# A change to a kernel

A Trainium2 kernel in raw Bass. Each change is traced through the code before it is run; then its result is given, and at the end why.

## The inputs

From the reference program:

~~~python
kernel_name = 'mk_xattn_ffn_d2_seqx_r4_8f4743'
~~~

The reference program's inputs, by name, type and shape:

~~~text
x: float32 [4, 1024, 256]
ctx_1024: float32 [4, 77, 256]
mask_BxSxS2_ik0: int32 [4, 1024, 77]
L0_xattn_Wq: float32 [256, 256]
L0_xattn_bq: float32 [256]
L0_xattn_Wk: float32 [256, 256]
L0_xattn_bk: float32 [256]
L0_xattn_Wv: float32 [256, 256]
L0_xattn_bv: float32 [256]
L0_xattn_Wo: float32 [256, 256]
L0_xattn_bo: float32 [256]
L0_ffn_W1: float32 [256, 1024]
L0_ffn_b1: float32 [1024]
L0_ffn_quantum_phases: float32 [1024]
L0_ffn_quantum_weights_real: float32 [1024]
L0_ffn_quantum_weights_imag: float32 [1024]
L0_ffn_W2: float32 [1024, 256]
L0_ffn_b2: float32 [256]
L1_xattn_W_kv: float32 [256, 512]
L1_xattn_b_kv: float32 [512]
L1_xattn_W_q: float32 [256, 256]
L1_xattn_b_q: float32 [256]
L1_xattn_W_o: float32 [256, 256]
L1_xattn_b_o: float32 [256]
L1_ffn_w_gate: float32 [704, 256]
L1_ffn_w_up: float32 [704, 256]
L1_ffn_w_down: float32 [256, 704]
~~~

## The kernel

This version passes the check below. Parts that the changes do not touch are left out, as marked.

~~~python
from contextlib import ExitStack
import concourse.bass as bass
from concourse import mybir
P = 128
ALU = mybir.AluOpType
ACT = mybir.ActivationFunctionType
AX = mybir.AxisListType
# ... lines 8 to 13 stand in the diff
KC = D // P
R = S // P
T = B * R
HK = H * KV
NCH = -(-HK // P)
HKP = NCH * P
CH = [c * P // KV for c in range(NCH)]
NJ = 3
VW = HD + 1
QB = 16
NF1 = -(-FF1 // P)
# ... lines 25 to 30 left out
GU_COLS = 2 * NF1 * D
W4_COLS = GU_COLS + KC * NF1 * P
W4_PIECES = 8
PIECE = W4_COLS // W4_PIECES
PB = PIECE // QB
C_BQ, C_BK, C_BV, C_B1, C_TH, C_WR, C_WI, C_END = 0, 4, 8, 12, 20, 28, 36, 44
def valid(t, n=T):
    return not isinstance(t, int) or 0 <= t < n
def wait(eng, sem, count):
    if not isinstance(count, int) or count > 0:
        eng.wait_ge(sem, count)
# ... lines 42 to 52 left out
def build(nc, x_in, ctx_in, mask_in, att0_in, att1_in, w1_in, w2_in, w4_in, cols_in, rows_in,
          blockmask_in, headmask_in, ident_in, out):
    with ExitStack() as ctx:
        def sb(name, shape, dt=F32):
            return ctx.enter_context(nc.sbuf_tensor(name, shape, dt))
        def sem(name):
            return ctx.enter_context(nc.semaphore(name))
        x = sb("x", [P, T, D])
        ident = sb("ident", [P, P])
        identb = sb("identb", [P, P], BF16)
        keyident = sb("keyident", [KV, 6 * KV], BF16)
        cols = sb("cols", [P, C_END])
        rows = sb("rows", [P, 3, D])
        blockmask = sb("blockmask", [P, NCH * NJ])
        headmask = sb("headmask", [P, 8])
        ctxc = sb("ctxc", [P, KC, B, 3 * KV])
        kT = sb("kT", [P, KC, B * KV])
        wat = [sb(f"wat{l}", [P, KC, 4 * D + HD]) for l in range(2)]
        kblk = sb("kblk", [P, B, KC, 8 * KV])
        vblk = sb("vblk", [P, B, NCH * NJ * VW])
# ... lines 73 to 86 stand in the diff
        in_x0, in_x, in_w1, in_mask, in_ffn, in_w4 = (
            sem(n) for n in ("in_x0", "in_x", "in_w1", "in_mask", "in_ffn", "in_w4"))
        w4_max, w4_scale, w4_inv, w4_scaled, w4_val, w4_exp, w4_pow, w4_sum, w4_round, w4_done = (
# ... lines 90 to 106 stand in the diff
            for k in range(KC):
                mm = nc.tensor.matmul(self.psK[h][:, 0:B * KV], wat[:, k, D + h * P:D + (h + 1) * P],
                                      ctxc[:, k, :, 0:KV], start=(k == 0), stop=(k == KC - 1))
            mm.then_inc(self.k_mm, 1)
        for k in range(KC):
            mm = nc.tensor.matmul(self.psB[:, 0:D],
                                  cols[:, C_BV + 2 * l + k:C_BV + 2 * l + k + 1].broadcast_to([P, P]),
                                  wat[:, k, 2 * D:3 * D], start=(k == 0), stop=(k == KC - 1))
        mm.then_inc(self.bias_mm, 1)
        for b in range(B):
            if b >= 2:
                pe.wait_ge(self.vblk_done, b - 1)
            for c in range(NCH):
                off, v0 = (c * P) % KV, 3 * D + CH[c] * HD
                for k in range(KC):
                    mm = nc.tensor.matmul(self.psV[b % 2][:, c * NJ * HD:(c + 1) * NJ * HD],
                                          ctxc[:, k, b, off:off + P], wat[:, k, v0:v0 + NJ * HD],
                                          start=(k == 0), stop=(k == KC - 1))
            mm.then_inc(self.v_mm, 1)
    def on_scalar(self, act):
        for h in range(KC):
            act.wait_ge(self.k_mm, h + 1)
            self.nc.scalar.activation(self.g["kT"][:, h, :], self.psK[h][:, 0:B * KV], ACT.Identity,
                                      bias=self.g["cols"][:, C_BK + 2 * self.l + h:C_BK + 2 * self.l + h + 1]
# ... lines 131 to 133 left out
        ve.tensor_tensor(self.g["kblk"][:, b, h, :].rearrange("p (n k) -> p n k", n=8),
                         self.g["kT"][:, h, b * KV:(b + 1) * KV].unsqueeze(1).broadcast_to([P, 8, KV]),
                         self.g["headmask"][:, :].unsqueeze(2).broadcast_to([P, 8, KV]),
                         ALU.mult).then_inc(self.kblk_done, 1)
# ... lines 138 to 140 left out
    def on_vector(self, dve):
# ... lines 142 to 149 left out
        for b in range(B):
# ... lines 151 to 154 left out
            nc.vector.tensor_tensor(vb[:, :, 0:HD],
                                    self.psV[b % 2][:, 0:NCH * NJ * HD].rearrange("p (n w) -> p n w", w=HD),
                                    g["blockmask"][:, :].unsqueeze(2).broadcast_to([P, NCH * NJ, HD]),
                                    ALU.mult).then_inc(self.vblk_done, 1)
def first_blocks(nc, sem, g):
    x, ident, identb, keyident, cols, wat = (g[n] for n in ("x", "ident", "identb", "keyident", "cols", "wat"))
    expo, coef, thb = g["expo"], g["coef"], g["thb"]
    with ExitStack() as ctx:
        def ps(name, shape, dt=F32):
            return ctx.enter_context(nc.psum_tensor(name, shape, dt))
        ang = ctx.enter_context(nc.sbuf_tensor("ang", [P, 4, 16], F32))
        blocks = ContextBlocks(nc, sem, g, 0, [ps(f"psK{h}", [P, 512]) for h in range(KC)],
                               [ps(f"psV{n}", [P, 512]) for n in range(2)], ps("psB", [P, 512]))
        in_const, in_ctx, in_w0, ang_link, ang_ready, sin_ready = (
            sem(n) for n in ("in_const", "in_ctx", "in_w0", "ang_link", "ang_ready", "sin_ready"))
        with nc.Block() as block:
            @block.sync
            def _(sp):
                ctx_in = g["ctx_in"].rearrange("(k p) (b n) -> k p b n", p=P, b=B)
                for rep in range(3):
                    for k in range(KC):
                        sp.dma_start(g["ctxc"][:, k, :, rep * KV:(rep + 1) * KV], ctx_in[k]).then_inc(in_ctx, 16)
                sp.dma_start(wat[0][:], g["att0_in"].rearrange("(k p) n -> p k n", p=P)).then_inc(in_w0, 16)
                xv = g["x_in"].rearrange("b (p r) d -> b p r d", r=R)
                sp.dma_start(x[:, 0:R, :], xv[0]).then_inc(g["in_x0"], 16)
# ... lines 180 to 187 stand in the diff
                                 g["mask_in"][b].rearrange("(p r) k -> p (r k)", r=R)).then_inc(g["in_mask"], 16)
                sp.dma_start(wat[1][:], g["att1_in"].rearrange("(k p) n -> p k n", p=P)).then_inc(g["in_w1"], 16)
            @block.tensor
            def _(pe):
                pe.wait_ge(in_ctx, 16 * 6)
                pe.wait_ge(in_const, 16 * 5)
                pe.wait_ge(in_w0, 16)
                blocks.on_tensor(pe)
            @block.scalar
            def _(act):
                for dst, src in ((cols, "cols_in"), (g["headmask"], "headmask_in"), (g["rows"], "rows_in"),
                                 (g["blockmask"], "blockmask_in"), (ident, "ident_in")):
                    act.dma_start(dst[:], g[src]).then_inc(in_const, 16)
# ... lines 201 to 205 left out
            def _(pool):
                nc.gpsimd.memset(expo[:, 0:1], -0.5)
                nc.gpsimd.memset(expo[:, 1:2], 1e-5)
                pool.wait_ge(in_const, 16 * 5)
                nc.gpsimd.tensor_copy(identb[:], ident[:])
# ... lines 211 to 214 left out
            def _(dve):
# ... lines 216 to 235 left out
                link(nc.vector.tensor_tensor(cs, ang[:, 3, 8:16], cols[:, C_WR:C_WR + 8], ALU.mult))
                link(nc.vector.tensor_tensor(sn, ang[:, 3, 0:8], cols[:, C_WI:C_WI + 8], ALU.mult))
                link(nc.vector.tensor_tensor(sn, sn, cs, ALU.add))
                link(nc.vector.scalar_tensor_tensor(coef[:], sn, 0.1, cols[:, C_WI:C_WI + 8], ALU.mult, ALU.mult))
                blocks.on_vector(dve)
def w4_scales(nc, dve, g, n):
    piece = g["w4"][:, n * PIECE:(n + 1) * PIECE].rearrange("p (b q) -> p b q", q=QB)
    sc, inv, neg = (g["w4scale"][:, j, n, :] for j in range(3))
    nc.vector.tensor_reduce(sc, piece, AX.X, ALU.max, apply_absolute_value=True).then_inc(g["w4_max"], 1)
    dve.wait_ge(g["w4_max"], n + 1)
    nc.vector.tensor_scalar(sc, sc, 1.0 / 6.0, 1e-12, ALU.mult, ALU.max).then_inc(g["w4_scale"], 1)
    dve.wait_ge(g["w4_scale"], n + 1)
    nc.vector.reciprocal(inv, sc).then_inc(g["w4_inv"], 1)
    nc.vector.tensor_scalar(neg, sc, -1.0, None, ALU.mult)
    dve.wait_ge(g["w4_inv"], n + 1)
    nc.vector.tensor_scalar(inv, inv, 1.0 - 2.0 ** -22, None, ALU.mult).then_inc(g["w4_scaled"], 1)
def w4_scale_up(nc, pool, g, n):
    piece = g["w4"][:, n * PIECE:(n + 1) * PIECE].rearrange("p (b q) -> p b q", q=QB)
    pool.wait_ge(g["w4_scaled"], n + 1)
# ... lines 255 to 270 stand in the diff
    nc.gpsimd.tensor_tensor(piece, w, piece, ALU.subtract).then_inc(g["w4_round"], 1)
    pool.wait_ge(g["w4_round"], n + 1)
    piece = piece.rearrange("p (b q) -> p b q", q=QB)
# ... lines 274 to 287 stand in the diff
        for m in range(2):
            for k in range(KC):
# ... lines 290 to 299 stand in the diff
                pe.wait_ge(g["in_w1"], 16)
                blocks.on_tensor(pe)
                for b in range(B):
                    if b >= 2:
                        pe.wait_ge(mb_done, b - 1)
                    for r in range(R):
                        t = b * R + r
                        mm = nc.tensor.transpose(psM[b % 2][:, r * P:(r + 1) * P], mb[:, t * KV:(t + 1) * KV],
                                                 identb[:])
                    mm.then_inc(mb_mm, 1)
                pe.wait_ge(blocks.kT_ready, KC)
                pe.wait_ge(blocks.bias_done, 1)
# ... lines 312 to 317 stand in the diff
            @block.scalar
            def _(act):
                blocks.on_scalar(act)
                for b in range(B):
                    act.wait_ge(mb_mm, b + 1)
# ... lines 323 to 335 stand in the diff
    wat, kblk, vblk = g["wat"][l], g["kblk"], g["vblk"]
    scale = float(HD) ** -0.5
    ROW = 2 * l
    with ExitStack() as ctx:
        def sb(name, shape, dt=F32):
            return ctx.enter_context(nc.sbuf_tensor(f"a{l}_{name}", shape, dt))
        def ps(name, shape, dt=F32):
            return ctx.enter_context(nc.psum_tensor(f"a{l}_{name}", shape, dt))
        def sm(name):
            return sem(f"a{l}_{name}")
        st = sb("st", [P, 2, 6])
        mv = sb("mv", [P, 2, 2])
        rstd = sb("rstd", [P, 2, 1])
        xhat = sb("xhat", [P, 2, D])
        xTs = sb("xTs", [P, 2, KC * P])
# ... lines 351 to 355 left out
        on = sb("on", [P, 2, D])
# ... lines 357 to 361 left out
        psY = ps("psY", [P, 512])
        pad_set, st_set, mv_ready, ve_set, rstd_ready, xhat_ready, bias_added = (sm(n) for n in (
            "pad_set", "st_set", "mv_ready", "ve_set", "rstd_ready", "xhat_ready", "bias_added"))
        xT_mm, xT_copied, q_mm, q_copied, score_mm, mx_set, shifted_ready, prob_mm, prob_ready = (sm(n) for n in (
            "xT_mm", "xT_copied", "q_mm", "q_copied", "score_mm", "mx_set", "shifted_ready", "prob_mm", "prob_ready"))
        pv_mm, rden_set, on_ready, oT_mm, oT_copied, y_mm, x_done = (sm(n) for n in (
            "pv_mm", "rden_set", "on_ready", "oT_mm", "oT_copied", "y_mm", "x_done"))
        FIRST, LAST, LOOP_FROM, LOOP_TO = -3, T + 2, 5, T - 3
# ... lines 370 to 558 left out
def ffn_sine(nc, sem, g):
    x, ident, cols, rows, expo = (g[n] for n in ("x", "ident", "cols", "rows", "expo"))
    w1, w2, coef, thb = g["w1"], g["w2"], g["coef"], g["thb"]
    G = 4
    NG = T // G
    NF = FF0 // P
    N = G * P
    AHEAD = 3
    with ExitStack() as ctx:
        def sb(name, shape, dt=F32):
            return ctx.enter_context(nc.sbuf_tensor(f"s_{name}", shape, dt))
        def ps(name, shape, dt=F32):
            return ctx.enter_context(nc.psum_tensor(f"s_{name}", shape, dt))
        def sm(name):
            return sem(f"s_{name}")
        st = sb("st", [P, G, 6])
        mv = sb("mv", [P, G, 2])
        rstd = sb("rstd", [P, G, 1])
        xhat = sb("xhat", [P, G, D])
        xTs = sb("xTs", [P, 2, KC, N])
# ... lines 579 to 582 left out
        hid = sb("hid", [P, 4, N])
        psH = [ps(f"psH{n}", [P, N]) for n in range(4)]
        psY = [ps(f"psY{n}", [P, 2, D]) for n in range(2)]
        psX = [ps(f"psX{n}", [P, G, P]) for n in range(KC)]
        st_set, mv_ready, ve_set, rstd_ready, xhat_ready, bias_added, xT_mm, xT_copied = (sm(n) for n in (
            "st_set", "mv_ready", "ve_set", "rstd_ready", "xhat_ready", "bias_added", "xT_mm", "xT_copied"))
        h_mm, arg_ready, turn_set, turns_set, red_set, red_ready, sine_ready, pre_ready, hid_ready = (
            sm(n) for n in ("h_mm", "arg_ready", "turn_set", "turns_set", "red_set", "red_ready", "sine_ready",
                            "pre_ready", "hid_ready"))
        hid_used, x_done = sm("hid_used"), sm("x_done")
        FIRST, LAST, LOOP_FROM, LOOP_TO = -1, NG + 1, 1, NG - 1
        def at(s, f):
            return s + f // NF, f % NF
        with nc.Block() as block:
            @block.vector
            def _(dve):
                def residual(s):
                    wait(dve, hid_used, NF * (s + 1))
                    wait(dve, bias_added, G * (s + 1))
                    for b in range(2):
                        xs = x[:, bass.ds(s * G + 2 * b, 2), :]
                        nc.vector.tensor_tensor(xs, xs, psY[b][:], ALU.add).then_inc(x_done, 1)
                def normalise(s, q):
                    t = s * G + q
                    wait(dve, rstd_ready, t + 1)
                    wait(dve, xT_mm, s)
                    nc.vector.tensor_scalar(xhat[:, q, :], x[:, t, :], mv[:, q, 0:1], rstd[:, q, :],
                                            ALU.subtract, ALU.mult).then_inc(xhat_ready, 1)
                def step(s, u):
# ... lines 612 to 623 stand in the diff
                            wait(dve, sine_ready, n + 1)
                            wait(dve, hid_ready, n - 1)
                            nc.vector.scalar_tensor_tensor(pre[:, f1 % 2, :], sine[:, f1 % 2, :],
                                                           coef[:, f1:f1 + 1], psH[f1 % 4][:], ALU.mult, ALU.add
                                                           ).then_inc(pre_ready, 1)
                        if f < 2 and valid(s + 1, NG):
                            for q in (2 * f, 2 * f + 1):
                                nc.vector.bn_stats(st[:, q, :], x[:, (s + 1) * G + q, :]).then_inc(st_set, 1)
                            wait(dve, st_set, (s + 1) * G + 2 * f + 2)
                        s2, f2 = at(s, f + AHEAD)
                        if valid(s2, NG):
# ... lines 635 to 637 left out
                            nc.vector.tensor_scalar(k, a, 1.0 / TWO_PI, MAGIC, ALU.mult, ALU.add
                                                    ).then_inc(turn_set, 1)
                            wait(dve, turn_set, n + 1)
                            nc.vector.tensor_scalar(k, k, MAGIC, -TWO_PI, ALU.subtract, ALU.mult
                                                    ).then_inc(turns_set, 1)
                            wait(dve, turns_set, n + 1)
                            nc.vector.tensor_tensor(a, a, k, ALU.add).then_inc(red_set, 1)
                            wait(dve, red_set, n + 1)
                            nc.vector.tensor_scalar(a, a, PI_IN, -PI_IN, ALU.min, ALU.max).then_inc(red_ready, 1)
                        if valid(s + 1, NG):
                            if f < 2:
                                for q in (2 * f, 2 * f + 1):
                                    nc.vector.bn_aggr(mv[:, q, :], st[:, q, :]).then_inc(mv_ready, 1)
# ... lines 651 to 653 left out
                run_steps(dve, step, FIRST, LAST, LOOP_FROM, LOOP_TO)
            @block.gpsimd
            def _(pool):
                def step(s, u):
                    if valid(s + 1, NG):
                        for q in range(G):
                            t = (s + 1) * G + q
                            wait(pool, mv_ready, t + 1)
                            nc.gpsimd.tensor_tensor(rstd[:, q, :], mv[:, q, 1:2], expo[:, 1:2], ALU.add).then_inc(ve_set, 1)
                            wait(pool, ve_set, t + 1)
                            nc.gpsimd.tensor_tensor(rstd[:, q, :], rstd[:, q, :], expo[:, 0:1], ALU.pow
                                                    ).then_inc(rstd_ready, 1)
                        for q in range(G):
                            t = (s + 1) * G + q
# ... lines 668 to 681 stand in the diff
                def step(s, u):
                    for f in range(NF):
                        if valid(s, NG):
                            n = NF * s + f
                            wait(act, pre_ready, n + 1)
                            wait(act, hid_used, n - 3)
                            nc.scalar.activation(hid[:, f % 4, :], pre[:, f % 2, :], ACT.Relu,
                                                 bias=cols[:, C_B1 + f:C_B1 + f + 1]).then_inc(hid_ready, 1)
                        s1, f1 = at(s, f + 1)
                        if valid(s1, NG):
# ... lines 692 to 696 left out
                        if f == 4 and valid(s + 1, NG):
                            wait(act, xT_mm, s + 2)
                            for k in range(KC):
                                last = nc.scalar.copy(xTs[:, 1 - u, k, :], psX[k][:].rearrange("p q n -> p (q n)"))
                            last.then_inc(xT_copied, 1)
                        s2, f2 = at(s, f + AHEAD)
                        if valid(s2, NG):
# ... lines 704 to 710 left out
            def _(pe):
                pe.wait_ge(g["in_ffn"], 32)
                def step(s, u):
                    for f in range(NF):
                        s2, f2 = at(s, f + AHEAD)
                        if valid(s2, NG):
                            n = NF * s2 + f2
                            if f2 == 0:
                                wait(pe, xT_copied, s2 + 1)
                            wait(pe, pre_ready, n - 3)
                            for k in range(KC):
                                mm = nc.tensor.matmul(psH[f2 % 4][:], w1[:, k, f2 * P:(f2 + 1) * P],
                                                      xTs[:, u if f + AHEAD < NF else 1 - u, k, :],
                                                      start=(k == 0), stop=(k == KC - 1))
                            mm.then_inc(h_mm, 1)
                        if valid(s, NG):
                            wait(pe, hid_ready, NF * s + f + 1)
                            for q in range(G):
                                if f == 0 and q % 2 == 0:
                                    wait(pe, x_done, 2 * (s - 1) + q // 2 + 1)
                                mm = nc.tensor.matmul(psY[q // 2][:, q % 2, :], hid[:, f % 4, q * P:(q + 1) * P],
                                                      w2[:, f, :], start=(f == 0 and q % 2 == 0),
                                                      stop=(f == NF - 1), skip_group_check=True)
                            mm.then_inc(hid_used, 1)
                        if f == 3 and valid(s + 1, NG):
                            wait(pe, xhat_ready, G * (s + 2))
                            for k in range(KC):
                                for q in range(G):
                                    mm = nc.tensor.transpose(psX[k][:, q, :], xhat[:, q, k * P:(k + 1) * P], ident[:])
# ... lines 740 to 746 stand in the diff
    with ExitStack() as ctx:
        def sb(name, shape, dt=F32):
            return ctx.enter_context(nc.sbuf_tensor(f"f_{name}", shape, dt))
        def ps(name, shape, dt=F32):
            return ctx.enter_context(nc.psum_tensor(f"f_{name}", shape, dt))
        def sm(name):
            return sem(f"f_{name}")
# ... lines 754 to 784 stand in the diff
            return ap.unsqueeze(2).broadcast_to([P, n, QB])
# ... lines 786 to 841 stand in the diff
                        wait(dve, quant["h"]["val_ready"], i - 1)
                        nc.vector.tensor_tensor(hid[:, u, :].rearrange("p (m n) -> p m n", m=2),
# ... lines 844 to 850 stand in the diff
            @block.gpsimd
            def _(pool):
                def scale_up(k, src, t, u):
                    q = quant[k]
                    wait(pool, q["scaled_ready"], t + 1)
                    nc.gpsimd.tensor_tensor(blocks(q["val"][:, u, :]), blocks(src), spread(q["inv"][:, u, :], q["n"]),
                                            ALU.mult).then_inc(q["val_ready"], 1)
                def scale_down(k, t, u, used, count):
                    q = quant[k]
                    wait(pool, q["round_ready"], t + 1)
                    wait(pool, used, count)
                    nc.gpsimd.tensor_tensor(blocks(q["res"][:, u, 0:q["n"] * QB]), blocks(q["val"][:, u, :]),
# ... lines 863 to 883 stand in the diff
                def step(i, u):
                    v = 1 - u
                    if valid(i):
                        wait(act, gu_mm, 2 * i + 1)
                        wait(act, hid_ready, i - 1)
                        nc.scalar.activation(silu[:, u, :].rearrange("p (m n) -> p m n", m=2), psG[:, :, 0:HALF],
                                             ACT.Silu).then_inc(silu_ready, 1)
                    if valid(i + 1):
# ... lines 892 to 898 stand in the diff
                            wait(act, hT_mm, 2 * t + n + 1)
                            if n == 0:
                                wait(act, y_mm, t - 1)
                            nc.scalar.copy(hTs[:, u, c0 * P:c1 * P], psT[n][:, 0:(c1 - c0) * P]
                                           ).then_inc(hT_copied, 1)
                run_steps(act, step, FIRST, LAST, LOOP_FROM, LOOP_TO)
            @block.tensor
            def _(pe):
# ... lines 907 to 929 stand in the diff
                        mm.then_inc(xT_mm, 1)
                    if valid(i - 2):
                        t = i - 2
                        wait(pe, pad_set, 2)
                        wait(pe, quant["h"]["res_ready"], t + 1)
                        for n, (c0, c1) in enumerate(HT):
                            wait(pe, hT_copied, 2 * (t - 1) + n + 1)
                            for c in range(c0, c1):
                                mm = nc.tensor.transpose(psT[n][:, (c - c0) * P:(c - c0 + 1) * P],
                                                         quant["h"]["res"][:, u, c * P:(c + 1) * P], ident[:])
                            mm.then_inc(hT_mm, 1)
                        wait(pe, x_done, t)
                        for n, (c0, c1) in enumerate(HT):
                            wait(pe, hT_copied, 2 * t + n + 1)
                            for c in range(c0, c1):
                                mm = nc.tensor.matmul(psY[:, 0:D], hTs[:, u, c * P:(c + 1) * P], wdT[:, c, :],
                                                      start=(c == 0), stop=(c == NF1 - 1))
                        mm.then_inc(y_mm, 1)
                run_steps(pe, step, FIRST, LAST, LOOP_FROM, LOOP_TO)
            @block.sync
            def _(sp):
                for t in range(0, T, OUT_TILES):
# ... lines 952 to 1009 left out
~~~

## The check

Each version is built for the chip and then run in the instruction-level simulator with its race detector on. The run must end, and the outputs must be finite and agree with the reference within bounds. A version can fail by a data race, a semaphore race, a deadlock, NaN or inf, wrong values, a read of memory that it has not written, or a refusal by the build. The simulator fills memory that was never written with NaN and refuses most reads of bytes that still belong to an earlier tile.

## Change 1, to the kernel above

~~~diff
--- before.py
+++ after.py
@@ -8,6 +8,7 @@
 F32 = mybir.dt.float32
 BF16 = mybir.dt.bfloat16
 I32 = mybir.dt.int32
+F32R = mybir.dt.float32r
 B, S, D, KV = 4, 1024, 256, 77
 H, HD = 16, 16
 FF0, FF1 = 1024, 704
@@ -73,14 +74,8 @@
         mask = sb("mask", [P, T * KV], I32)
         mb = sb("mb", [P, T * KV], BF16)
         mbT = sb("mbT", [KV, T * P], BF16)
-        wff = sb("wff", [P, KC * 2 * FF1 + NF1 * D])
-        w1 = wff[:, 0:KC * FF0].rearrange("p (k n) -> p k n", k=KC)
-        w2 = wff[:, KC * FF0:KC * FF0 + FF0 // P * D].rearrange("p (k n) -> p k n", k=FF0 // P)
-        wguT = wff[:, 0:KC * 2 * FF1].rearrange("p (k n) -> p k n", k=KC)
-        wdT = wff[:, KC * 2 * FF1:].rearrange("p (c n) -> p c n", c=NF1)
         w4 = sb("w4", [P, W4_COLS])
         w4scale = sb("w4scale", [P, 3, W4_PIECES, PB])
-        w4pow = sb("w4pow", [P, 2, PIECE])
         expo = sb("expo", [P, 2])
         coef = sb("coef", [P, 8])
         thb = sb("thb", [P, 8])
@@ -90,17 +85,23 @@
             sem(n) for n in ("w4_max", "w4_scale", "w4_inv", "w4_scaled", "w4_val", "w4_exp", "w4_pow", "w4_sum",
                              "w4_round", "w4_done"))
         g = locals()
-        first_blocks(nc, sem, g)
-        attention(nc, sem, 0, g)
-        ffn_sine(nc, sem, g)
+        with ExitStack() as early:
+            g["w1"] = early.enter_context(nc.sbuf_tensor("w1", [P, KC, FF0], F32))
+            g["w2"] = early.enter_context(nc.sbuf_tensor("w2", [P, FF0 // P, D], F32))
+            g["w4pow"] = early.enter_context(nc.sbuf_tensor("w4pow", [P, 4, PIECE], F32))
+            first_blocks(nc, sem, g)
+            attention(nc, sem, 0, g)
+            ffn_sine(nc, sem, g)
+        g["wgu"] = ctx.enter_context(nc.sbuf_tensor("wgu", [P, 2, KC, 2 * FF1], F32R))
+        g["wdT"] = ctx.enter_context(nc.sbuf_tensor("wdT", [P, NF1, D], F32))
         second_blocks(nc, sem, g)
         attention(nc, sem, 1, g)
         ffn_fp4(nc, sem, g)
 class ContextBlocks:
     def __init__(self, nc, sem, g, l, psK, psV, psB):
         self.nc, self.g, self.l, self.psK, self.psV, self.psB = nc, g, l, psK, psV, psB
-        for n in ("k_mm", "kT_ready", "kblk_done", "v_mm", "vblk_done", "bias_mm", "bias_done"):
-            self.__dict__[n] = sem(f"b{l}_{n}")
+        self.k_mm, self.kT_ready, self.kblk_done, self.v_mm, self.vblk_done, self.bias_mm, self.bias_done = (
+            sem(f"b{l}_{n}") for n in ("k_mm", "kT_ready", "kblk_done", "v_mm", "vblk_done", "bias_mm", "bias_done"))
     def on_tensor(self, pe):
         nc, l, ctxc, wat, cols = self.nc, self.l, self.g["ctxc"], self.g["wat"][self.l], self.g["cols"]
         for h in range(KC):
@@ -180,8 +181,8 @@
                 for b in range(1, B):
                     sp.dma_start(x[:, b * R:(b + 1) * R, :], xv[b]).then_inc(g["in_x"], 16)
                 w1v, w2v = (g[n].rearrange("(k p) n -> p k n", p=P) for n in ("w1_in", "w2_in"))
-                sp.dma_start(g["w1"], w1v).then_inc(g["in_ffn"], 16)
-                sp.dma_start(g["w2"], w2v).then_inc(g["in_ffn"], 16)
+                sp.dma_start(g["w1"][:], w1v).then_inc(g["in_ffn"], 16)
+                sp.dma_start(g["w2"][:], w2v).then_inc(g["in_ffn"], 16)
                 sp.dma_start(g["w4"][:], g["w4_in"]).then_inc(g["in_w4"], 16)
                 for b in range(B):
                     sp.dma_start(g["mask"][:, b * R * KV:(b + 1) * R * KV],
@@ -255,16 +256,16 @@
     nc.gpsimd.tensor_tensor(piece, piece, g["w4scale"][:, 1, n, :].unsqueeze(2).broadcast_to([P, PB, QB]),
                             ALU.mult).then_inc(g["w4_val"], 1)
 def w4_powers(nc, dve, g, n):
-    piece, w = g["w4"][:, n * PIECE:(n + 1) * PIECE], g["w4pow"][:, n % 2, :]
+    piece, w = g["w4"][:, n * PIECE:(n + 1) * PIECE], g["w4pow"][:, n % 4, :]
     dve.wait_ge(g["w4_val"], n + 1)
-    if n >= 2:
-        dve.wait_ge(g["w4_round"], n - 1)
+    if n >= 4:
+        dve.wait_ge(g["w4_round"], n - 3)
     nc.vector.tensor_scalar(w.bitcast(I32), piece.bitcast(I32), 0x7F800000, 0x00400000, ALU.bitwise_and,
                             ALU.bitwise_or).then_inc(g["w4_exp"], 1)
     dve.wait_ge(g["w4_exp"], n + 1)
     nc.vector.tensor_scalar(w, w, 1.5, 2.0 ** 22, ALU.max, ALU.mult).then_inc(g["w4_pow"], 1)
 def w4_rounding(nc, pool, g, n):
-    piece, w = g["w4"][:, n * PIECE:(n + 1) * PIECE], g["w4pow"][:, n % 2, :]
+    piece, w = g["w4"][:, n * PIECE:(n + 1) * PIECE], g["w4pow"][:, n % 4, :]
     pool.wait_ge(g["w4_pow"], n + 1)
     nc.gpsimd.tensor_tensor(piece, w, piece, ALU.add).then_inc(g["w4_sum"], 1)
     pool.wait_ge(g["w4_sum"], n + 1)
@@ -274,14 +275,14 @@
     nc.gpsimd.tensor_tensor(piece, piece, g["w4scale"][:, 2, n, :].unsqueeze(2).broadcast_to([P, PB, QB]),
                             ALU.mult).then_inc(g["w4_done"], 1)
 def second_blocks(nc, sem, g):
-    ident, identb, mb, mbT, w4, wguT, wdT = (g[n] for n in ("ident", "identb", "mb", "mbT", "w4", "wguT", "wdT"))
+    ident, identb, mb, mbT, w4, wgu, wdT = (g[n] for n in ("ident", "identb", "mb", "mbT", "w4", "wgu", "wdT"))
     with ExitStack() as ctx:
         def ps(name, shape, dt=F32):
             return ctx.enter_context(nc.psum_tensor("m_" + name, shape, dt))
         psX = [ps(f"psX{n}", [P, 512]) for n in range(4)]
         psM = [ps(f"psM{n}", [KV, 8 * P], BF16) for n in range(2)]
         blocks = ContextBlocks(nc, sem, g, 1, psX[0:2], [ps(f"psV{n}", [P, 512]) for n in range(2)], psX[2])
-        mb_mm, mb_done, w_mm, w_copied = sem("mb_mm"), sem("mb_done"), sem("w_mm"), sem("w_copied")
+        mb_mm, mb_done, w_mm, w_copied, w_low = (sem(n) for n in ("mb_mm", "mb_done", "w_mm", "w_copied", "w_low"))
         gu = w4[:, 0:GU_COLS].rearrange("p (m j k) -> p m j k", m=2, j=NF1)
         dn = w4[:, GU_COLS:].rearrange("p (j n) -> p j n", j=KC)
         groups = []
@@ -290,10 +291,11 @@
                 for j0 in (0, 3):
                     n = min(3 * P, FF1 - j0 * P)
                     groups.append(([gu[:, m, j, k * P:(k + 1) * P] for j in range(j0, j0 + 3)],
-                                   wguT[:, k, m * FF1 + j0 * P:m * FF1 + j0 * P + n], n))
+                                   [wgu[:, part, k, m * FF1 + j0 * P:m * FF1 + j0 * P + n] for part in range(2)],
+                                   n))
         for c in range(0, NF1, 2):
             groups.append(([dn[:, j, q * P:(q + 1) * P] for q in (c, c + 1) for j in range(KC)],
-                           wdT[:, c:c + 2, :].rearrange("p c n -> p (c n)"), 4 * P))
+                           [wdT[:, c:c + 2, :].rearrange("p c n -> p (c n)")], 4 * P))
         with nc.Block() as block:
             @block.tensor
             def _(pe):
@@ -312,6 +314,7 @@
                 for n, (srcs, _, _) in enumerate(groups):
                     if n >= 4:
                         pe.wait_ge(w_copied, n - 3)
+                        pe.wait_ge(w_low, n - 3)
                     for q, src in enumerate(srcs):
                         mm = nc.tensor.transpose(psX[n % 4][:, q * P:(q + 1) * P], src, ident[:])
                     mm.then_inc(w_mm, 1)
@@ -323,13 +326,18 @@
                     nc.scalar.copy(mbT[:, b * R * P:(b + 1) * R * P], psM[b % 2][:]).then_inc(mb_done, 1)
                 for n, (_, dst, cnt) in enumerate(groups):
                     act.wait_ge(w_mm, n + 1)
-                    nc.scalar.copy(dst, psX[n % 4][:, 0:cnt]).then_inc(w_copied, 1)
+                    nc.scalar.copy(dst[0], psX[n % 4][:, 0:cnt]).then_inc(w_copied, 1)
             @block.gpsimd
             def _(pool):
                 blocks.on_gpsimd(pool)
             @block.vector
             def _(dve):
                 blocks.on_vector(dve)
+                for n, (_, dst, cnt) in enumerate(groups):
+                    if len(dst) == 2:
+                        dve.wait_ge(w_copied, n + 1)
+                        nc.vector.tensor_tensor(dst[1], psX[n % 4][:, 0:cnt], dst[0].bitcast(F32), ALU.subtract
+                                                ).then_inc(w_low, 1)
 def attention(nc, sem, l, g):
     x, ident, keyident, mbT, cols, rows, expo = (
         g[n] for n in ("x", "ident", "keyident", "mbT", "cols", "rows", "expo"))
@@ -612,12 +620,14 @@
                     for f in range(NF):
                         if f == 0 and valid(s - 1, NG):
                             residual(s - 1)
+                        if isinstance(s, int) and s == -1 and f >= 4:
+                            if f == 4:
+                                dve.wait_ge(g["in_w4"], 16)
+                            w4_scales(nc, dve, g, 2 * (f - 4))
+                            w4_scales(nc, dve, g, 2 * (f - 4) + 1)
                         if isinstance(s, int) and s == 0:
-                            if f == 0:
-                                dve.wait_ge(g["in_w4"], 16)
-                            w4_scales(nc, dve, g, f)
-                        if isinstance(s, int) and s == NG - 1:
-                            w4_powers(nc, dve, g, f)
+                            for n in {3: (0, 1), 4: (2, 3), 5: (4,), 6: (5, 6), 7: (7,)}.get(f, ()):
+                                w4_powers(nc, dve, g, n)
                         s1, f1 = at(s, f + 1)
                         if valid(s1, NG):
                             n = NF * s1 + f1
@@ -668,14 +678,15 @@
                             wait(pool, xhat_ready, t + 1)
                             nc.gpsimd.tensor_tensor(x[:, t, :], x[:, t, :], rows[:, 1, :], ALU.add
                                                     ).then_inc(bias_added, 1)
+                    if isinstance(s, int) and s == -1:
+                        for n in range(W4_PIECES):
+                            w4_scale_up(nc, pool, g, n)
                     if isinstance(s, int) and s == 0:
                         for n in range(W4_PIECES):
-                            w4_scale_up(nc, pool, g, n)
+                            w4_rounding(nc, pool, g, n)
+                    if isinstance(s, int) and s == NG - 1:
                         pool.wait_ge(g["in_mask"], 16 * B)
                         nc.gpsimd.tensor_scalar(g["mb"][:], g["mask"][:], 0.0, MASKED, ALU.is_equal, ALU.mult)
-                    if isinstance(s, int) and s == NG - 1:
-                        for n in range(W4_PIECES):
-                            w4_rounding(nc, pool, g, n)
                 run_steps(pool, step, FIRST, LAST, LOOP_FROM, LOOP_TO)
             @block.scalar
             def _(act):
@@ -740,7 +751,7 @@
                             mm.then_inc(xT_mm, 1)
                 run_steps(pe, step, FIRST, LAST, LOOP_FROM, LOOP_TO)
 def ffn_fp4(nc, sem, g):
-    x, ident, expo, wguT, wdT, out = (g[n] for n in ("x", "ident", "expo", "wguT", "wdT", "out"))
+    x, ident, expo, wgu, wdT, out = (g[n] for n in ("x", "ident", "expo", "wgu", "wdT", "out"))
     NX, NH = D // QB, FF1 // QB
     HALF = FF1 // 2
     OUT_TILES = 4
@@ -754,31 +765,38 @@
         st = sb("st", [P, 2, 6])
         mv = sb("mv", [P, 2, 2])
         rstd = sb("rstd", [P, 2, 1])
+        shift = sb("shift", [P, 2, 1])
         xhat = sb("xhat", [P, 2, D])
-        xTs = sb("xTs", [P, 2, KC * P])
+        xTs = sb("xTs", [P, 2, 2, KC * P], F32R)
         silu = sb("silu", [P, 2, FF1])
         hid = sb("hid", [P, 2, FF1])
         hTs = sb("hTs", [P, 2, NF1 * P])
-        quant = {}
+        quant, taken = {}, 0
+        old = g["kblk"][:].rearrange("p b k n -> p (b k n)")
         for kind, n, pad in (("x", NX, D), ("h", NH, NF1 * P)):
-            quant[kind] = dict(n=n, val=sb(kind + "val", [P, 2, n * QB]), pow=sb(kind + "pow", [P, 2, n * QB]),
-                               res=sb(kind + "res", [P, 2, pad]), am=sb(kind + "am", [P, 2, n]),
-                               inv=sb(kind + "inv", [P, 2, n]), neg=sb(kind + "neg", [P, 2, n]),
+            quant[kind] = dict(n=n, am=sb(kind + "am", [P, 2, n]), inv=sb(kind + "inv", [P, 2, n]),
+                               neg=sb(kind + "neg", [P, 2, n]),
                                **{e: sm(f"{kind}_{e}") for e in (
                                    "am_set", "scale_set", "inv_set", "scaled_ready", "val_ready", "exp_set",
-                                   "pow_set", "sum_set", "round_ready", "res_ready")})
+                                   "pow_ready", "sum_set", "round_ready", "res_ready")})
+            for part, width in (("val", n * QB), ("pow", n * QB), ("res", pad)):
+                if kind == "x":
+                    quant[kind][part] = sb(kind + part, [P, 2, width])
+                else:
+                    quant[kind][part] = old[:, taken:taken + 2 * width].rearrange("p (u n) -> p u n", u=2)
+                    taken += 2 * width
         psG = ps("psG", [P, 2, 512])
         psU = ps("psU", [P, 2, 512])
         psT = [ps(f"psT{n}", [P, 512]) for n in range(2)]
         psX = ps("psX", [P, 512])
         psY = ps("psY", [P, 512])
         HT = [(0, 3), (3, 6)]
-        pad_set, st_set, mv_ready, ve_set, rstd_ready, xhat_ready = (sm(n) for n in (
-            "pad_set", "st_set", "mv_ready", "ve_set", "rstd_ready", "xhat_ready"))
-        xT_mm, xT_copied, gu_mm, silu_ready, hid_ready, hT_mm, hT_copied, y_mm, x_done, stored = (sm(n) for n in (
-            "xT_mm", "xT_copied", "gu_mm", "silu_ready", "hid_ready", "hT_mm", "hT_copied", "y_mm", "x_done",
-            "stored"))
-        FIRST, LAST, LOOP_FROM, LOOP_TO = -4, T + 2, 5, T - 5
+        pad_set, st_set, mv_ready, ve_set, rstd_ready, shift_ready, xhat_ready = (sm(n) for n in (
+            "pad_set", "st_set", "mv_ready", "ve_set", "rstd_ready", "shift_ready", "xhat_ready"))
+        xT_mm, xT_high, xT_low, gu_mm, silu_ready, hid_ready, hT_mm, hT_copied, y_mm, x_done, stored = (
+            sm(n) for n in ("xT_mm", "xT_high", "xT_low", "gu_mm", "silu_ready", "hid_ready", "hT_mm",
+                            "hT_copied", "y_mm", "x_done", "stored"))
+        FIRST, LAST, LOOP_FROM, LOOP_TO = -5, T + 2, 5, T - 5
         def blocks(ap):
             return ap.rearrange("p (b q) -> p b q", q=QB)
         def spread(ap, n):
@@ -786,56 +804,45 @@
         with nc.Block() as block:
             @block.vector
             def _(dve):
-                def scales(k, src, t, u):
+                def largest(k, src, t, u):
                     q = quant[k]
+                    wait(dve, q["res_ready"], t - 1)
                     nc.vector.tensor_reduce(q["am"][:, u, :], blocks(src), AX.X, ALU.max,
                                             apply_absolute_value=True).then_inc(q["am_set"], 1)
+                def scale(k, t, u):
+                    q = quant[k]
                     wait(dve, q["am_set"], t + 1)
                     nc.vector.tensor_scalar(q["am"][:, u, :], q["am"][:, u, :], 1.0 / 6.0, 1e-12, ALU.mult, ALU.max
                                             ).then_inc(q["scale_set"], 1)
+                def inverse(k, t, u):
+                    q = quant[k]
                     wait(dve, q["scale_set"], t + 1)
-                    wait(dve, q["res_ready"], t - 1)
                     nc.vector.reciprocal(q["inv"][:, u, :], q["am"][:, u, :]).then_inc(q["inv_set"], 1)
                     nc.vector.tensor_scalar(q["neg"][:, u, :], q["am"][:, u, :], -1.0, None, ALU.mult)
+                def lowered(k, t, u):
+                    q = quant[k]
                     wait(dve, q["inv_set"], t + 1)
                     nc.vector.tensor_scalar(q["inv"][:, u, :], q["inv"][:, u, :], 1.0 - 2.0 ** -22, None, ALU.mult
                                             ).then_inc(q["scaled_ready"], 1)
-                def rounding(k, t, u):
+                def exponents(k, t, u):
                     q = quant[k]
+                    wait(dve, q["val_ready"], t + 1)
+                    nc.vector.tensor_scalar(q["pow"][:, u, :].bitcast(I32), q["val"][:, u, :].bitcast(I32), 0x7F800000,
+                                            0x00400000, ALU.bitwise_and, ALU.bitwise_or).then_inc(q["exp_set"], 1)
+                def powers(k, t, u):
+                    q = quant[k]
+                    wait(dve, q["exp_set"], t + 1)
+                    nc.vector.tensor_scalar(q["pow"][:, u, :], q["pow"][:, u, :], 1.5, 2.0 ** 22, ALU.max, ALU.mult
+                                            ).then_inc(q["pow_ready"], 1)
+                def rounding(t, u):
+                    q = quant["h"]
                     v, w = q["val"][:, u, :], q["pow"][:, u, :]
-                    wait(dve, q["val_ready"], t + 1)
-                    nc.vector.tensor_scalar(w.bitcast(I32), v.bitcast(I32), 0x7F800000, 0x00400000,
-                                            ALU.bitwise_and, ALU.bitwise_or).then_inc(q["exp_set"], 1)
-                    wait(dve, q["exp_set"], t + 1)
-                    nc.vector.tensor_scalar(w, w, 1.5, 2.0 ** 22, ALU.max, ALU.mult).then_inc(q["pow_set"], 1)
-                    wait(dve, q["pow_set"], t + 1)
+                    wait(dve, q["pow_ready"], t + 1)
                     nc.vector.tensor_tensor(v, w, v, ALU.add).then_inc(q["sum_set"], 1)
                     wait(dve, q["sum_set"], t + 1)
                     nc.vector.tensor_tensor(v, w, v, ALU.subtract).then_inc(q["round_ready"], 1)
                 def step(i, u):
                     v = 1 - u
-                    if valid(i - 1):
-                        rounding("h", i - 1, v)
-                    if valid(i + 2):
-                        rounding("x", i + 2, u)
-                    if valid(i + 4):
-                        nc.vector.bn_stats(st[:, u, :], x[:, i + 4, :]).then_inc(st_set, 1)
-                        wait(dve, st_set, i + 5)
-                    if valid(i + 3):
-                        t = i + 3
-                        wait(dve, rstd_ready, t + 1)
-                        wait(dve, quant["x"]["val_ready"], t - 1)
-                        nc.vector.tensor_scalar(xhat[:, v, :], x[:, t, :], mv[:, v, 0:1], rstd[:, v, :],
-                                                ALU.subtract, ALU.mult).then_inc(xhat_ready, 1)
-                    if valid(i + 4):
-                        nc.vector.bn_aggr(mv[:, u, :], st[:, u, :]).then_inc(mv_ready, 1)
-                    if valid(i + 3):
-                        wait(dve, xhat_ready, i + 4)
-                        scales("x", xhat[:, v, :], i + 3, v)
-                    if valid(i - 2):
-                        t = i - 2
-                        wait(dve, y_mm, t + 1)
-                        nc.vector.tensor_tensor(x[:, t, :], x[:, t, :], psY[:, 0:D], ALU.add).then_inc(x_done, 1)
                     if valid(i):
                         wait(dve, silu_ready, i + 1)
                         wait(dve, gu_mm, 2 * i + 2)
@@ -844,7 +851,45 @@
                                                 silu[:, u, :].rearrange("p (m n) -> p m n", m=2),
                                                 psU[:, :, 0:HALF], ALU.mult).then_inc(hid_ready, 1)
                         wait(dve, hid_ready, i + 1)
-                        scales("h", hid[:, u, :], i, u)
+                        largest("h", hid[:, u, :], i, u)
+                    if valid(i - 2):
+                        wait(dve, y_mm, i - 1)
+                        nc.vector.tensor_tensor(x[:, i - 2, :], x[:, i - 2, :], psY[:, 0:D], ALU.add
+                                                ).then_inc(x_done, 1)
+                    if valid(i):
+                        scale("h", i, u)
+                    if valid(i + 5):
+                        nc.vector.bn_stats(st[:, v, :], x[:, i + 5, :]).then_inc(st_set, 1)
+                    if valid(i):
+                        inverse("h", i, u)
+                        lowered("h", i, u)
+                    if valid(i + 2):
+                        exponents("x", i + 2, u)
+                    if valid(i + 1):
+                        wait(dve, xT_high, i + 2)
+                        nc.vector.tensor_tensor(xTs[:, v, 1, :], psX[:, 0:KC * P], xTs[:, v, 0, :].bitcast(F32),
+                                                ALU.subtract).then_inc(xT_low, 1)
+                    if valid(i + 4):
+                        wait(dve, rstd_ready, i + 5)
+                        wait(dve, xhat_ready, i + 3)
+                        nc.vector.tensor_scalar(shift[:, u, :], mv[:, u, 0:1], rstd[:, u, :], -1.0, ALU.mult,
+                                                ALU.mult).then_inc(shift_ready, 1)
+                    if valid(i + 5):
+                        wait(dve, st_set, i + 6)
+                    if valid(i + 2):
+                        powers("x", i + 2, u)
+                    if valid(i + 5):
+                        nc.vector.bn_aggr(mv[:, v, :], st[:, v, :]).then_inc(mv_ready, 1)
+                    if valid(i + 3):
+                        wait(dve, xhat_ready, i + 4)
+                        largest("x", xhat[:, v, :], i + 3, v)
+                        scale("x", i + 3, v)
+                        inverse("x", i + 3, v)
+                        lowered("x", i + 3, v)
+                    if valid(i):
+                        exponents("h", i, u)
+                        powers("h", i, u)
+                        rounding(i, u)
                 for u in range(2):
                     nc.vector.memset(quant["h"]["res"][:, u, FF1:], 0.0).then_inc(pad_set, 1)
                 run_steps(dve, step, FIRST, LAST, LOOP_FROM, LOOP_TO)
@@ -863,21 +908,28 @@
                                             spread(q["neg"][:, u, :], q["n"]), ALU.mult).then_inc(q["res_ready"], 1)
                 def step(i, u):
                     v = 1 - u
-                    if valid(i - 1):
-                        scale_down("h", i - 1, v, hT_mm, 2 * (i - 2))
+                    if valid(i):
+                        scale_up("h", hid[:, u, :], i, u)
                     if valid(i + 2):
+                        q = quant["x"]
+                        a, w = q["val"][:, u, :], q["pow"][:, u, :]
+                        wait(pool, q["pow_ready"], i + 3)
+                        nc.gpsimd.tensor_tensor(a, w, a, ALU.add).then_inc(q["sum_set"], 1)
+                        wait(pool, q["sum_set"], i + 3)
+                        nc.gpsimd.tensor_tensor(a, w, a, ALU.subtract).then_inc(q["round_ready"], 1)
                         scale_down("x", i + 2, u, xT_mm, i + 1)
-                    if valid(i + 4):
-                        t = i + 4
-                        wait(pool, mv_ready, t + 1)
-                        nc.gpsimd.tensor_tensor(rstd[:, u, :], mv[:, u, 1:2], expo[:, 1:2], ALU.add).then_inc(ve_set, 1)
-                        wait(pool, ve_set, t + 1)
-                        nc.gpsimd.tensor_tensor(rstd[:, u, :], rstd[:, u, :], expo[:, 0:1], ALU.pow
+                    if valid(i + 5):
+                        wait(pool, mv_ready, i + 6)
+                        wait(pool, xhat_ready, i + 4)
+                        nc.gpsimd.tensor_tensor(rstd[:, v, :], mv[:, v, 1:2], expo[:, 1:2], ALU.add
+                                                ).then_inc(ve_set, 1)
+                        wait(pool, ve_set, i + 6)
+                        nc.gpsimd.tensor_tensor(rstd[:, v, :], rstd[:, v, :], expo[:, 0:1], ALU.pow
                                                 ).then_inc(rstd_ready, 1)
                     if valid(i + 3):
                         scale_up("x", xhat[:, v, :], i + 3, v)
                     if valid(i):
-                        scale_up("h", hid[:, u, :], i, u)
+                        scale_down("h", i, u, hT_mm, 2 * (i - 1))
                 run_steps(pool, step, FIRST, LAST, LOOP_FROM, LOOP_TO)
             @block.scalar
             def _(act):
@@ -892,7 +944,13 @@
                         t = i + 1
                         wait(act, xT_mm, t + 1)
                         wait(act, gu_mm, 2 * (t - 1))
-                        nc.scalar.copy(xTs[:, v, :], psX[:, 0:KC * P]).then_inc(xT_copied, 1)
+                        nc.scalar.copy(xTs[:, v, 0, :], psX[:, 0:KC * P]).then_inc(xT_high, 1)
+                    if valid(i + 4):
+                        t = i + 4
+                        wait(act, shift_ready, t + 1)
+                        wait(act, quant["x"]["val_ready"], t - 1)
+                        nc.scalar.activation(xhat[:, u, :], x[:, t, :], ACT.Identity, bias=shift[:, u, :],
+                                             scale=rstd[:, u, :]).then_inc(xhat_ready, 1)
                     if valid(i - 2):
                         t = i - 2
                         for n, (c0, c1) in enumerate(HT):
@@ -907,23 +965,24 @@
                 def step(i, u):
                     v = 1 - u
                     if valid(i):
-                        wait(pe, xT_copied, i + 1)
+                        wait(pe, xT_low, i + 1)
                         for m, dst in enumerate((psG, psU)):
                             if m == 0:
                                 wait(pe, silu_ready, i)
                             else:
                                 wait(pe, hid_ready, i)
                             for h in range(2):
-                                for k in range(KC):
-                                    n0 = m * FF1 + h * HALF
-                                    mm = nc.tensor.matmul(dst[:, h, 0:HALF], xTs[:, u, k * P:(k + 1) * P],
-                                                          wguT[:, k, n0:n0 + HALF], start=(k == 0),
-                                                          stop=(k == KC - 1))
+                                n0 = m * FF1 + h * HALF
+                                terms = [(k, a, b) for k in range(KC) for a, b in ((1, 0), (0, 1), (0, 0))]
+                                for n, (k, a, b) in enumerate(terms):
+                                    mm = nc.tensor.matmul(dst[:, h, 0:HALF], xTs[:, u, a, k * P:(k + 1) * P],
+                                                          wgu[:, b, k, n0:n0 + HALF], start=(n == 0),
+                                                          stop=(n == len(terms) - 1))
                             mm.then_inc(gu_mm, 1)
                     if valid(i + 1):
                         t = i + 1
                         wait(pe, quant["x"]["res_ready"], t + 1)
-                        wait(pe, xT_copied, t)
+                        wait(pe, xT_low, t)
                         for k in range(KC):
                             mm = nc.tensor.transpose(psX[:, k * P:(k + 1) * P],
                                                      quant["x"]["res"][:, v, k * P:(k + 1) * P], ident[:])
~~~

### Trace

1. Hunks in order.
   - F32R is added.
   - `wff` and its views go. `w1`, `w2` and `w4pow` (now 4 slots) live in an `early` stack; `wgu` (F32R, 2 parts) and `wdT` follow it.
   - ContextBlocks semaphores are named explicitly.
   - The DMA destinations become `g["w1"][:]` and `g["w2"][:]`.
   - `w4_powers` and `w4_rounding` use `n % 4`.
   - `second_blocks` gains `w_low` and a Vector subtraction for the low parts.
   - `ffn_sine` moves scales to s=-1, powers and rounding to s=0, and `mb` to s=7.
   - `ffn_fp4` gets `shift` and a split `xTs`, reuses `kblk` for the h buffers, and sets FIRST to -5. Its Vector and Pool steps are reordered, and Scalar's step gains the xhat activation.

2. Space. With R=8, T=32, KC=2, NF1=6, the printed persistent buffers come to about 137,164 bytes per partition. Early adds 8192+8192+9216=25,600; late adds 22,528+6,144=28,672. In `ffn_fp4` the own buffers come to about 31.2 KB, so about 197,000 bytes against the ≈208 KiB (212,992) of the Trainium skill's SBUF page. Attention and sine have buffers in left-out lines, so their totals cannot be formed; growth there is 3.6 to 6.7 KB.

3. Does the h alias overrun `kblk`? It has 4*2*616=4928 floats; val 1408 + pow 1408 + res 1536 = 4352. It fits. Its new user is a separate function whose engine code sits in its own Block, after `attention(nc, sem, 1, g)`.

4. Who reads `w4pow`, `w1` or `w2` after `early` closes? `w4pow` is touched only by powers and rounding, both at s=0 of `ffn_sine`. `w1` and `w2` are read there too. `wgu` and `wdT` are written first in `second_blocks`. Nothing stale is read.

5. `ffn_sine`.
   - Vector at s=-1 does scales 0..7 for f=4..7. Pool at s=-1 does its rstd and bias work first, then scale_up n on `w4_scaled` n+1.
   - At s=0 Vector does powers 0,1 at f=3 and 2,3 at f=4. Power 4 at f=5 needs `w4_round` 1, which rounding 0 gives after `w4_pow` 1. Power 7 needs 4.
   - Pool's rounding follows its wait on `xhat_ready` 8. The normalise call is in left-out lines, but Tensor's transposes at f=3 need it. The h_mm of the next tile, which feeds Vector at f=5, needs those transposes, so normalising has to come before that point.
   - Slot n%4 is reused only after rounding n-4. No cycle shows.

6. `second_blocks`. There are 8 two-part groups, then 3 single ones. Tensor at n waits `w_low` n-3; the last, n=10, needs 7 of 8. Vector reads bank n%4 after `w_copied` n+1, so Scalar has finished with it, and Tensor's rewrite at n+4 waits for both counters. Group 7's low part is not needed by Tensor. The low part reads `dst[0]` after it is written. This closes.

7. F32R operands: both sides of the gate/up matmul are F32R, written by Scalar copies and Vector subtractions, with 352 columns per bank, `start` on term 0 and `stop` on term 5. Each h has its own bank of `psG` or `psU`. The Trainium skill does not say how F32R rounds; the three terms cover high and low parts.

8. `ffn_fp4`, x side. At step i Tensor transposes tile i+1 after `xT_low` i+1 (tile i). Scalar copies high after `xT_mm` i+2, and Vector forms low after `xT_high` i+2. The old `xTs` slot is covered by `gu_mm` 2i, awaited by Scalar. Tensor's gate/up of tile i waits `xT_low` i+1, from Vector's previous step. Slots alternate consistently.

9. Statistics path. Vector's `bn_aggr` on tile i+5 releases Pool's rstd, used one step later by shift on tile i+4. Scalar's xhat of tile i+4 waits `wait(act, shift_ready, t + 1)` and is read by Vector's `largest("x", ...)` at the next step. During the fill, i=-4..1, no residual is valid, so these waits resolve: shift for tile 0 comes at i=-4, and by the end of i=1 six shifts exist.

10. Does the residual's new place close a cycle? Vector step order: hid and largest of tile i, then `wait(dve, y_mm, i - 1)` for tile i-2, and only later shift(i+4) with `.then_inc(shift_ready, 1)`. Scalar step order: silu(i), high copy (i+1), xhat(i+4), then the `hT_copied` copies of tile i-2. Trip i=2:
    - Vector stands at `wait(dve, y_mm, 1)`. The increment comes from Tensor's down matmul of tile 0, in Tensor's step 2 (`t = i - 2`).
    - That matmul stands behind `wait(pe, hT_copied, 2 * t + n + 1)`, i.e. 1. The only increments of `hT_copied` are Scalar's copies for t=0, in Scalar's step 2.
    - Those copies stand after xhat of tile 6, which waits `shift_ready` 7.
    - Shifts for tiles 0..6 are issued at Vector steps -4..2; the seventh is in step 2, after the residual wait.

    Vector waits for Tensor, Tensor for Scalar, Scalar for Vector.

11. Could an increment slip past? Per the skill's PSUM page, the Vector and Scalar queues are strict FIFO, so neither reaches a later instruction. `y_mm` counts one per tile and no earlier tile than 0 exists, so count 1 cannot come early. Six shifts are at most available. i=2 is unrolled (`LOOP_FROM` is 5), and `valid(0)` and `valid(6)` both hold. No guard skips the wait, since 1 > 0.

12. Remaining places: Pool's step i does h scale_up, x rounding and scale_down, rstd, x scale_up, then h scale_down; h scale_down awaits Vector's rounding at the end of the same step. That closes by itself, but at i=2 Vector never gets there.

13. Forecast: the strongest finding is the three-engine cycle at `ffn_fp4` step 2, which holds on every schedule. The earlier hunks show no certain fault; a build refusal over F32R or attention space remains only a remote alternative. The version should hang, or the cycle should be found as a deadlock.

Verdict before the run: it deadlocks (chance of passing: 3 in 100).

### Result

The version deadlocked.

~~~text
DeadlockException: Deadlock detected!
simulate(): machine quiescent with 40 timeline(s) still parked — deadlock:
  core 0 I-5265: parked on SemWait { wait: SyncWait { sync_type: semaphore, id: 241, ant_name: Some("f_y_mm"), wait_mode: sem_ge_imm, wait_value: Some(1), wait_reg: None }, receive_overhead_ns: 7 }
  core 0 I-5795: parked on SemWait { wait: SyncWait { sync_type: semaphore, id: 219, ant_name: Some("f_h_scaled_ready"), wait_mode: sem_ge_imm, wait_value: Some(3), wait_reg: None }, receive_overhead_ns: 35 }
[cut]
~~~

## Trying a fix

Step 10 found this cycle. The message shows its Vector link, `f_y_mm` at 1, and `f_h_scaled_ready` at 3, Pool's wait for tile 2; the other parked lines are cut. Scalar must issue the `hT_copied` copies before the `shift_ready` wait, which leaves Vector's new order intact.

~~~diff
--- before.py
+++ after.py
@@ -946,10 +946,4 @@
                         wait(act, gu_mm, 2 * (t - 1))
                         nc.scalar.copy(xTs[:, v, 0, :], psX[:, 0:KC * P]).then_inc(xT_high, 1)
-                    if valid(i + 4):
-                        t = i + 4
-                        wait(act, shift_ready, t + 1)
-                        wait(act, quant["x"]["val_ready"], t - 1)
-                        nc.scalar.activation(xhat[:, u, :], x[:, t, :], ACT.Identity, bias=shift[:, u, :],
-                                             scale=rstd[:, u, :]).then_inc(xhat_ready, 1)
                     if valid(i - 2):
                         t = i - 2
@@ -960,4 +954,10 @@
                             nc.scalar.copy(hTs[:, u, c0 * P:c1 * P], psT[n][:, 0:(c1 - c0) * P]
                                            ).then_inc(hT_copied, 1)
+                    if valid(i + 4):
+                        t = i + 4
+                        wait(act, shift_ready, t + 1)
+                        wait(act, quant["x"]["val_ready"], t - 1)
+                        nc.scalar.activation(xhat[:, u, :], x[:, t, :], ACT.Identity, bias=shift[:, u, :],
+                                             scale=rstd[:, u, :]).then_inc(xhat_ready, 1)
                 run_steps(act, step, FIRST, LAST, LOOP_FROM, LOOP_TO)
             @block.tensor
~~~

At step i the copies of tile i-2 need only Tensor's transposes, whose inputs come from earlier steps, so `y_mm` reaches i-1 and Vector goes on to the shift of tile i+4. `xhat` of that tile is first read at step i+1, so its later place opens no new cycle. Counts and space do not change. A race or a value error that the deadlock hid remains the main risk. Chance of passing: 88 in 100.

The patched version passed the check.

The run confirms that the patch cures the fault and that the values agree within bounds; it was not run on a chip. Scalar's xhat loses its place ahead of the copies. The forecast's "need only Tensor's transposes" is false: `wait(act, y_mm, t - 1)` also stands there, served by Tensor's down matmul of tile i-4, in its step i-2. Nor "must" Scalar change: issuing Vector's shift before the residual also opens the ring by the printed order, not run.

## Why change 1 failed

A wait on an in-order engine must not need, directly or through other engines, an increment that the same engine issues later, in that step or in a later one. The rule comes from the code plus the Trainium skill's statement that the Scalar and Vector queues are strict FIFO.

Before the change Vector wrote xhat itself, and Scalar had no wait on a Vector increment of the same step ahead of its `hT_copied` copies. A chip would hang too, since the skill's hang page names an unsatisfiable set of semaphore waits as a usual cause.

The trace in hindsight. The forecast was right, and step 10 decided it. Step 12 holds too: it has Vector never reach the end of step 2, and Pool's `scaled_ready` wait for tile 2 is parked.

The space sum of step 2 and the normalise order of step 5 rested partly on left-out lines. The first run reached the simulator, so the open doubts about F32R operands and attention space end as far as the build is concerned. The first run did not settle the numeric result of the F32R split; the patched version's pass does, within the check's bounds.

To carry over. When a change reorders software-pipelined steps on several in-order engines, place each wait of one middle step beside the increment that satisfies it, and follow engine to engine to see whether the chain returns to an instruction that the first engine issues later, in the same step or in a later one.
